# A change to a kernel

A Trainium2 kernel in raw Bass. Each change is traced through the code before it is run; then its result is given, and at the end why.

## The inputs

From the reference program:

~~~python
kernel_name = 'mk_adaln_d1_jaxref_r4_ba4b26'
_drawn_inputs = setup_inputs
def setup_inputs(seed: int=0):
    np.random.seed(seed)
    _w = jnp.asarray
    def _L0_attn_setup():
        import jax, jax.numpy as jnp
        import numpy as np
        NUM_HEADS = 16
        key = jax.random.key(seed)
        k1, k2, k3, k4 = jax.random.split(key, 4)
        B, N, D = (4, 512, 256)
        inputs = jax.random.normal(k1, (B, N, D), dtype=jnp.float32)
        w_in = jax.random.normal(k2, (3 * D, D), dtype=jnp.float32) * D ** (-0.5)
        w_out = jax.random.normal(k3, (D, D), dtype=jnp.float32) * D ** (-0.5)
        b_out = jax.random.normal(k4, (D,), dtype=jnp.float32) * 0.02
        return {'inputs': inputs, 'w_in': w_in, 'w_out': w_out, 'b_out': b_out}
    _L0_attn_in = _L0_attn_setup()
    def _L0_ffn_setup():
        import jax, jax.numpy as jnp
        import numpy as np
        DIM = 256
        def _reference_tuple_inner(x, W_r, W_k, W_v, mu_r, mu_k):
            B, T, C = x.shape
            x_prev = jnp.concatenate([jnp.zeros((B, 1, C), x.dtype), x[:, :-1, :]], axis=1)
            xr = mu_r * x + (1.0 - mu_r) * x_prev
            xk = mu_k * x + (1.0 - mu_k) * x_prev
            r = jax.nn.sigmoid(jnp.einsum('btc,dc->btd', xr, W_r))
            k = jnp.einsum('btc,dc->btd', xk, W_k)
            k_act = jnp.square(jax.nn.relu(k))
            out = r * jnp.einsum('btc,dc->btd', k_act, W_v)
            new_state = x[:, -1, :]
            return (out, new_state)
        key = jax.random.key(seed)
        ks = jax.random.split(key, 6)
        B, T, C = (8, 512, DIM)
        x = jax.random.normal(ks[0], (B, T, C), dtype=jnp.float32)
        s = 1.0 / np.sqrt(C)
        W_r = jax.random.uniform(ks[1], (C, C), jnp.float32, -s, s)
        W_k = jax.random.uniform(ks[2], (C, C), jnp.float32, -s, s)
        W_v = jax.random.uniform(ks[3], (C, C), jnp.float32, -s, s)
        mu_r = jax.random.uniform(ks[4], (C,), jnp.float32)
        mu_k = jax.random.uniform(ks[5], (C,), jnp.float32)
        return {'x': x, 'W_r': W_r, 'W_k': W_k, 'W_v': W_v, 'mu_r': mu_r, 'mu_k': mu_k}
    _L0_ffn_in = _L0_ffn_setup()
    _L0_c = _w((lambda *s: np.random.randn(*s).astype(np.float32) * 0.05)(8, 256))
    _L0_wmod = _w((lambda *s: np.random.randn(*s).astype(np.float32) * 0.05)(256, 6 * 256) * 256 ** (-0.5))
    _d = {'L0_attn_inputs': _L0_attn_in['inputs'], 'L0_attn_w_in': _L0_attn_in['w_in'], 'L0_attn_w_out': _L0_attn_in['w_out'], 'L0_attn_b_out': _L0_attn_in['b_out'], 'L0_ffn_W_r': _L0_ffn_in['W_r'], 'L0_ffn_W_k': _L0_ffn_in['W_k'], 'L0_ffn_W_v': _L0_ffn_in['W_v'], 'L0_ffn_mu_r': _L0_ffn_in['mu_r'], 'L0_ffn_mu_k': _L0_ffn_in['mu_k'], 'L0_c': _L0_c, 'L0_wmod': _L0_wmod}
    _x0 = _d['L0_attn_inputs']
    _d['L0_attn_inputs'] = jax.random.normal(jax.random.fold_in(jax.random.key(seed), 1), (8, 1024, 256), dtype=_x0.dtype)
    del _x0
    return _d
def setup_inputs(seed=0):
    import zlib
    import numpy as np
    out = dict(_drawn_inputs(seed))
    spreads = {}
    factors = {'L0_attn_b_out': 25.454,
     'L0_ffn_W_r': 8.0,
     'L0_ffn_W_k': 3.02,
     'L0_ffn_W_v': 2.769,
     'L0_ffn_mu_r': 8.0,
     'L0_ffn_mu_k': 5.006}
    for name, (base, spread) in spreads.items():
        noise = np.random.default_rng([zlib.crc32(name.encode()), seed]).standard_normal(out[name].shape)
        drawn = base * np.exp(spread * noise) if base else spread * noise
        out[name] = jnp.asarray(drawn.astype(out[name].dtype))
    for name, factor in factors.items():
        out[name] = (out[name] * factor).astype(out[name].dtype)
    return out
~~~

## The kernel

This version passes the check below. Parts that the changes do not touch are left out, as marked.

~~~python
from contextlib import ExitStack
import concourse.bass as bass
from concourse import mybir
F32 = mybir.dt.float32
F32R = mybir.dt.float32r
BF16 = mybir.dt.bfloat16
I32 = mybir.dt.int32
ALU = mybir.AluOpType
ACT = mybir.ActivationFunctionType
AX_X = mybir.AxisListType.X
P = 128
B, N, D, H = 8, 1024, 256, 16
HD = D // H
KC = D // P
NT = N // P
G = 4
HALF = 512
QT = 256
STEPS = 12
COL_BANKS, ROW_BANKS = 2, 4
EPS = 1e-5
SCALE = float(HD) ** -0.5
MASKED = -3.0e38
Q_PARTS = (0, 0, 1)
K_PARTS = (0, 1, 0)
ROWS = len(Q_PARTS) * HD
MROWS = 2
ROW_TILE = 64
MAX_AT = ROW_TILE - MROWS
FILL = 2 * 2 * len(Q_PARTS) * 16
PLACED = 2 * MROWS * 16
COL_STEPS = [(P * j, HALF, j) for j in range(4)] + [(max(HALF, P * j), N, j) for j in range(NT)]
DIAGONAL = [t for t, (q0, _, j) in enumerate(COL_STEPS) if q0 == P * j]
def bank_heads(width):
    return ((0, 2), (1, 3)) if width <= QT else ((0,), (1,), (2,), (3,))
COL_HEADS = [bank_heads(q1 - q0) for q0, q1, _ in COL_STEPS]
COL_FIRST = [sum(len(n) for n in COL_HEADS[:t]) for t in range(STEPS + 1)]
COLS = COL_FIRST[STEPS]
def row_units():
    units = []
    for i in range(NT):
        spans = [(0, P * (i + 1))] if i < 4 else [(0, HALF), (HALF, P * (i + 1))]
        for second, (k0, k1) in enumerate(spans):
            units += [(i, heads, k0, k1, second) for heads in bank_heads(k1 - k0)]
    return units
ROW_UNITS = row_units()
FIRST_HALF = sum(1 for u in ROW_UNITS if u[0] < 4)
MT0 = 20
ORDER = ROW_UNITS[:MT0] + ["mt0"] + ROW_UNITS[MT0:]
MT1 = len(ORDER)
UNITS = MT1 + 1
PER_STEP = [4, 4, 4, 4, 5, 2, 4, 4, 2, 4, 2, 2]
assert sum(PER_STEP) == len(ORDER)
V_EARLY, V_STEPS, QK_STEPS, T_STEPS = (7, 9), (0, 3), (4, 5, 7, 8), (3, 5, 7, 9)
BACK_UNITS = ("out", "norm", "recept", "key", "value")
BACK_STEPS = dict(zip(BACK_UNITS, (2, 6, 10, 11, 13)))
BACK_END = 16
TAIL_START = (8, 11, 15, 18)
TAIL_TICKS = TAIL_START[-1] + BACK_END - STEPS
W_QK, W_V, W_R, W_K, W_F, W_O = 0, 1024, 1536, 2048, 2560, 3072
W_FIXED, W_ALL = 3072, 3584
def build(nc, x, w_in_t, w_out_t, b_out, w_r_t, w_k_t, w_v_t, mu_r, mu_k, c_t, wmod, out):
    x_tiles = x.rearrange("b (t p) c -> b p t c", p=P)
    out_tiles = out.rearrange("b (t p) c -> b p t c", p=P)
    def wait(eng, sem, value):
        if not (isinstance(value, int) and value <= 0):
            eng.wait_ge(sem, value)
    with ExitStack() as ctx:
        def sb(name, shape, dt=F32):
            return ctx.enter_context(nc.sbuf_tensor(name, shape, dt))
        def ps(name, shape, dt=F32):
            return ctx.enter_context(nc.psum_tensor(name, shape, dt))
        def sem(name):
            return ctx.enter_context(nc.semaphore(name))
        passed = {name: sem(f"passed_{name}") for name in ("sp", "pool", "dve")}
        def wait_apart(eng, name, semaphore, value):
            if not (isinstance(value, int) and value <= 0):
                eng.wait_ge(semaphore, value)
                eng.sem_inc(passed[name], 1)
# ... lines 80 to 82 left out
        dense_ps = ps("dense_ps", [P, 2, QT])
# ... lines 84 to 91 left out
        mod_t = sb("mod_t", [P, B * 8])
# ... lines 93 to 95 left out
        q_stack = [sb(f"q_stack{i}", [P, 2, G // 2, HALF], F32R) for i in range(2)]
        k_stack = [sb(f"k_stack{i}", [P, 2, G // 2, HALF], F32R) for i in range(2)]
        q_parts = [sb(f"q_part{i}", [P, N], F32R) for i in range(2)]
        k_parts = [sb(f"k_part{i}", [P, N], F32R) for i in range(2)]
        v_ones = sb("v_ones", [P, NT, H, HD, 2])
        weights = sb("weights", [P, 2, G, HALF])
        max_a = sb("max_a", [P, NT, G])
        max_b = sb("max_b", [P, 4, G])
        max_parts = [sb(f"max_parts{i}", [P, P], F32R) for i in range(2)]
        max_rows = [sb(f"max_rows{i}", [2 * MROWS * 8, P], F32R) for i in range(2)]
        val_out = [sb(f"val_out{i}", [P, HALF]) for i in range(2)]
        att = sb("att", [P, KC, N])
        sums = [sb(f"sums{i}", [P, G * HALF // 32]) for i in range(2)]
        recips = sb("recips", [P, KC, HALF])
# ... lines 110 to 119 left out
        h_full = sb("h_full", [P, KC, QT])
# ... lines 121 to 128 left out
        rstd_c = sb("rstd_c", [P, 2])
        shift_c = sb("shift_c", [P, 2])
        xn_c = sb("xn_c", [P, 2, D])
# ... lines 132 to 140 left out
        gate_rows = nc.dram_tensor("gate_rows", (B, 3 * D), F32, kind="Internal").ap()
        recip_rows = [nc.dram_tensor(f"recip_rows{i}", (H, HALF), F32, kind="Internal").ap() for i in range(2)]
# ... lines 143 to 159 left out
        max_chain = sem("max_chain")
        max_split = sem("max_split")
# ... lines 162 to 176 left out
        rstd_a_done = sem("rstd_a_done")
        shift_a_done = sem("shift_a_done")
        xn_a_done = sem("xn_a_done")
        kinds = ("transposed", "qk", "v") + BACK_UNITS
        ready = {k: sem(f"ready_{k}") for k in kinds}
        free = {k: sem(f"free_{k}") for k in kinds}
        h_lo_done = sem("h_lo_done")
        part1_done = sem("part1_done")
        gates_att_in = sem("gates_att_in")
        gates_mix_in = sem("gates_mix_in")
        out_stored_tail = sem("out_stored_tail")
        xq_in = [sem(f"xq_in{i}") for i in range(2)]
        xb_done = sem("xb_done")
# ... lines 190 to 198 left out
        shift_c_done = sem("shift_c_done")
        xn_c_done = sem("xn_c_done")
# ... lines 201 to 220 left out
        gate_out = att_n[0:B].rearrange("p k n -> p (k n)")[:, 0:3 * D].rearrange("p (a n) -> p a n", a=3)
        def attends(kind):
            return kind in ("start", "second", "mid", "last")
        def fronts(kind):
            return kind in ("first", "start", "second", "mid")
        def backs(kind):
            return kind in ("second", "mid", "last", "drain")
        def has_rows(kind, s):
            return fronts(kind) if s == G - 1 else attends(kind)
        def has_late(kind, s):
            return backs(kind) if s == 0 else attends(kind)
        def pipeline(eng, body, after_first=None):
            body(-1, "first")
            if after_first:
                after_first()
            body(0, "start")
            body(1, "second")
            for b in range(2, B - 1):
                body(b, "mid")
            body(B - 1, "last")
            body(B, "drain")
        def timeline(b, kind):
            if kind == "drain":
                for t in range(TAIL_TICKS):
                    at = [(b - 1, G - 1, t + STEPS)] + [(b, s, t + STEPS - TAIL_START[s]) for s in range(G)]
                    yield 0, t, [(bb, s, u) for bb, s, u in at if 0 <= u < BACK_END]
                return
            for s in range(G):
                for t in range(STEPS):
                    at = []
                    if s > 0 and backs(kind):
                        at.append((b, s - 1, t + STEPS))
                    if s == 0 and kind in ("mid", "last"):
                        at.append((b - 1, G - 1, t + STEPS))
                    if backs(kind):
                        at.append((b, s, t))
                    if kind == "last" and s == G - 1:
                        at += [(b + 1, ss, t - TAIL_START[ss]) for ss in range(G)]
                    yield s, t, [(bb, ss, u) for bb, ss, u in at if 0 <= u < BACK_END]
        def exp_index(b, s, c):
            return b * (COLS * G) + (COLS * s + c)
        def bank_of(position, period, banks):
            if position >= banks:
                return position % banks, banks
            last = max(p for p in range(period) if p % banks == position)
            return position, position + period - last
        def val_index(b, s, t):
            return b * (STEPS * G) + (STEPS * s + t)
        def unit_index(b, s, u):
            return b * (UNITS * G) + (UNITS * (s + 1) + u)
        def quarters(b, s):
            return b * G + (s - G)
        def front_unit(b, kind, s, t):
            if s == 0 and attends(kind):
                if t in V_STEPS:
                    k = 2 + V_STEPS.index(t)
                    return "v", k, b * 4 + (k + 1)
                if t in QK_STEPS:
                    k = QK_STEPS.index(t)
                    return "qk", 4 + k, b * 8 + (4 + k + 1)
            if s == 1 and fronts(kind) and t in T_STEPS:
                k = T_STEPS.index(t)
                return "transposed", k, b * 4 + (4 + k + 1)
            if s == G - 1 and fronts(kind) and t in V_EARLY:
                k = V_EARLY.index(t)
                return "v", k, b * 4 + (4 + k + 1)
            if s == 2 and fronts(kind) and t in QK_STEPS:
                k = QK_STEPS.index(t)
                return "qk", k, b * 8 + (8 + k + 1)
            return None
        def back_unit(bb, s, u):
            for name, step in BACK_STEPS.items():
                if u == step:
                    return name, quarters(bb, s) + 1
            return None
        def dense_units(b, kind):
            units = []
            for s, t, at in timeline(b, kind):
                f = front_unit(b, kind, s, t)
                if f:
                    units.append((s, t, f[0], f[2]))
                for item in at:
                    u = back_unit(*item)
                    if u and item[0] < B:
                        units.append((s, t, *u))
            return units
        BEFORE = {"start": "first", "second": "start", "mid": "second", "last": "mid", "drain": "last"}
        def row_groups(t):
            first = sum(PER_STEP[:t])
            units = list(range(first, first + PER_STEP[t]))
            return units[:2], units[2:]
        def residual(bb, s):
            return xa[:, 2 * s:2 * s + 2, :] if bb == B else xq[s % 2][:]
        def recept_of(bb, s):
            return h_full[:] if bb == B and s % 2 else mix_out[:]
        def relu_of(bb):
            return xn_a[:] if bb == B else k_relu[:]
        def dense_of(bb, s):
            return row_ps[s][:].rearrange("p (a n) -> p a n", a=2) if bb == B else dense_ps[:]
# ... lines 320 to 336 left out
            def store_gates():
                sp.wait_ge(gates_done, 1)
                sp.dma_start(gate_rows, gate_out.rearrange("p a n -> p (a n)")).then_inc(gate_stored, 16)
                sp.wait_ge(gate_stored, 16)
            def hold(semaphore, value):
                wait_apart(sp, "sp", semaphore, value)
# ... lines 343 to 355 left out
            def place_max(stack, half):
                for part in range(MROWS):
                    for odd in range(2):
                        row, lo = ROW_TILE * odd + MAX_AT + part, 8 * (2 * part + odd)
                        sp.dma_start(stack[row:row + 1, half].rearrange("p g n -> p (g n)").bitcast(F32),
                                     max_rows[half][lo:lo + 8, :].bitcast(F32)).then_inc(max_placed[half], 16)
            def place_values(b, s, half):
                hold(val_copied, b * (2 * G) + (2 * s + half + 1))
                cols = slice(HALF * half, HALF * (half + 1))
                sp.dma_start(att[64 * (s % 2):64 * (s % 2) + 64, s // 2, cols],
                             val_out[half][0:P:2, :]).then_inc(att_placed[half], 16)
                sp.dma_start(sums[half][32 * s:32 * s + 32, :],
                             val_out[half][1:P:32, :]).then_inc(att_placed[half], 16)
            def spread_recips(b, half):
                hold(recip_done, b * 2 + (half + 1))
                sp.dma_start(recip_rows[half].rearrange("h n -> (h n)").rearrange("(p n) -> p n", p=P),
                             sums[half][:]).then_inc(recip_stored[half], 16)
                hold(recip_stored[half], b * 16 + 16)
                hold(att_done, b * 2 + half)
                for c in range(KC):
                    rows = recip_rows[half][8 * c:8 * c + 1, :]
                    sp.dma_start(recips[:, c, :], bass.AP(tensor=rows.tensor, offset=rows.offset,
                                                          ap=[[HALF, 8], [0, HD], [1, HALF]])
                                 ).then_inc(recip_in[half], 16)
            def load_residual(b, s):
                hold(out_stored[s % 2], (b * 2 + (s // 2 - 2)) * 16)
                sp.dma_start(xq[s % 2][:], x_tiles[b - 1:b, :, 2 * s:2 * s + 2, :]).then_inc(xq_in[s % 2], 16)
            def store_tail(s):
                sp.wait_ge(out_done, quarters(B, s) + 1)
                sp.dma_start(out_tiles[B - 1:B, :, 2 * s:2 * s + 2, :], residual(B, s)).then_inc(out_stored_tail, 16)
            def load_gates(b):
                hold(xb_done, b * G)
                sp.dma_start(gates_att[:].rearrange("p a n -> p (a n)"),
                             gate_rows[b:b + 1, 0:2 * D].partition_broadcast(P)).then_inc(gates_att_in, 16)
            def load_mix_gate(b):
                hold(out_done, quarters(b, 0))
                sp.dma_start(gates_mix[:], gate_rows[b - 1:b, 2 * D:3 * D].partition_broadcast(P)
                             ).then_inc(gates_mix_in, 16)
# ... lines 394 to 437 left out
        def _(pool):
# ... lines 439 to 456 left out
            def fill_ones():
                pool.wait_ge(setup_done, 3)
                nc.gpsimd.memset(v_ones[:], 1.0).then_inc(ones_done, 1)
                pool.wait_ge(ones_done, 1)
            def rstd(var, mv, out_t, shift, mv_done, var_done, rstd_done, shift_done, xn_done, count):
                wait_apart(pool, "pool", mv_done, count)
                wait(pool, xn_done, count - 1)
                nc.gpsimd.tensor_scalar(shift[:], mv[:, :, 0], -1.0, None, ALU.mult)
                nc.gpsimd.tensor_scalar(var[:], mv[:, :, 1], EPS, None, ALU.add).then_inc(var_done, 1)
                pool.wait_ge(var_done, count)
                nc.gpsimd.tensor_tensor(out_t[:], var[:], neg_half[:], ALU.pow).then_inc(rstd_done, 1)
                pool.wait_ge(rstd_done, count)
                nc.gpsimd.tensor_tensor(shift[:], shift[:], out_t[:], ALU.mult).then_inc(shift_done, 1)
            def select(b, s, t):
                wait_apart(pool, "pool", exp_done, exp_index(b, s, COL_FIRST[t + 1]))
                w = weights[:, t % 2, :, 0:P]
                nc.gpsimd.affine_select(out=w, in_=w, compare_op=ALU.is_ge, fill=0.0, base=0,
                                        pattern=[[0, G], [1, P]], channel_multiplier=-1).then_inc(sel_done, 1)
            def front(b, kind, s, t):
                if s == 1 and fronts(kind) and t + 1 in T_STEPS:
                    k = T_STEPS.index(t + 1)
                    rstd(var_a, mv_a, rstd_a, shift_a, mv_a_done, var_a_done, rstd_a_done, shift_a_done, xn_a_done,
                         b * 4 + (4 + k + 1))
                unit = front_unit(b, kind, s, t - 2)
                if unit and unit[0] == "transposed":
                    _, k, count = unit
                    cols = slice(QT * k, QT * (k + 1))
                    pool.wait_ge(free["transposed"], count)
                    nc.gpsimd.tensor_tensor(h_lo[:, :, cols], h_full[:], h_hi[:, :, cols].bitcast(F32),
                                            ALU.subtract).then_inc(h_lo_done, 1)
            def gate_out_weights(b):
                pool.wait_ge(gates_att_in, (b + 1) * 16)
                pool.wait_ge(ready["transposed"], b * 4 + (8 if b < B - 1 else 4))
                wait(pool, w_out_done, b)
                g = gates_att[:, 0:1, :].broadcast_to([P, KC, D])
                nc.gpsimd.tensor_tensor(gated[:], w_out[:], g, ALU.mult).then_inc(w_gated, 1)
                pool.wait_ge(w_gated, b + 1)
                wait(pool, ready["out"], b * G)
                hi, lo = (w[:, W_O:W_ALL].rearrange("p (k n) -> p k n", k=KC) for w in (w_hi, w_lo))
                nc.gpsimd.tensor_copy(hi, gated[:]).then_inc(w_out_hi_done, 1)
                pool.wait_ge(w_out_hi_done, b + 1)
                nc.gpsimd.tensor_tensor(lo, gated[:], hi.bitcast(F32), ALU.subtract).then_inc(w_out_done, 1)
            def back(b, s, u):
# ... lines 500 to 535 left out
                if u == 15:
                    if s == 0:
                        pool.wait_ge(gates_mix_in, b * 16)
                    pool.wait_ge(free["value"], q + 1)
                    gh = gates_mix[:].rearrange("p (a n) -> p a n", a=1).broadcast_to([P, 2, D])
                    nc.gpsimd.tensor_tensor(recept_of(b, s), recept_of(b, s), gh, ALU.mult).then_inc(scaled_done, 1)
                    if not tail:
                        pool.wait_ge(scaled_done, q + 1)
                        nc.gpsimd.tensor_tensor(xr, xr, mix_out[:], ALU.add).then_inc(out_done, 1)
                        pool.wait_ge(out_done, q + 1)
                        nc.gpsimd.dma_start(out_tiles[b - 1:b, :, 2 * s:2 * s + 2, :], xr
                                            ).then_inc(out_stored[s % 2], 16)
            def body(b, kind):
                for s, t, at in timeline(b, kind):
                    front(b, kind, s, t)
                    for item in at:
                        back(*item)
                    if t == 6 and s == G - 1 and attends(kind):
                        gate_out_weights(b)
                    if attends(kind) and t in DIAGONAL:
                        select(b, s, t)
            pipeline(nc.gpsimd, body, fill_ones)
        @block.scalar
        def _(act):
            act.wait_ge(cond_loaded, 32)
            nc.scalar.activation(c_tanh, c_sb, ACT.Tanh, scale=0.5).then_inc(tanh_done, 1)
            act.wait_ge(w_loaded, 80)
            nc.scalar.activation(w_hi[:, 0:W_FIXED], w_raw, ACT.Copy).then_inc(w_hi_done, 1)
            act.wait_ge(setup_done, 3)
            def fill_first_keys():
                for half in range(2):
                    act.wait_ge(free["qk"], 2 * (half + 1))
                    cols = slice(HALF * half, HALF * (half + 1))
                    for r, part in enumerate(K_PARTS):
                        for odd in range(2):
                            at = ROW_TILE * odd + HD * r
                            nc.scalar.dma_start(k_stack[0][at:at + HD, half].bitcast(F32),
                                                k_parts[part][32 * odd:32 * odd + 32, cols].bitcast(F32)
                                                ).then_inc(stack_filled[0][half], 16)
            def exps(b, s, t, c):
                q0, q1, _ = COL_STEPS[t]
                heads = COL_HEADS[t][c - COL_FIRST[t]]
                n = len(heads)
                act.wait_ge(cols_ready, exp_index(b, s, c) + 1)
                if c == COL_FIRST[t]:
                    wait(act, val_done, val_index(b, s, t) - 1)
                bank, _ = bank_of(COLS * s + c, COLS * G, COL_BANKS)
                nc.scalar.activation(weights[:, t % 2, heads[0]:heads[-1] + 1:2, 0:q1 - q0],
                                     col_ps[bank][:, 0:n * (q1 - q0)].rearrange("p (h q) -> p h q", h=n),
                                     ACT.Exp, scale=SCALE).then_inc(exp_done, 1)
            def copy_values(b, s, half):
                act.wait_ge(val_done, val_index(b, s, 12 if half else 4))
                wait(act, att_placed[half], (b * G + s) * 32)
                nc.scalar.activation(val_out[half][:], val_ps[:], ACT.Copy).then_inc(val_copied, 1)
            def front(b, kind, s, t):
                unit = front_unit(b, kind, s, t - 1)
                if not unit:
                    return
                name, k, count = unit
                act.wait_ge(ready[name], count)
                if name == "v":
                    if k == 0:
                        act.wait_ge(ones_done, 1)
                    last_use = val_index(b, 0, 0) if k >= 2 else val_index(b, G, 0)
                    wait(act, val_done, last_use - (6 - 2 * k if k < 3 else 0))
                    nc.scalar.activation(v_ones[:, 2 * k:2 * k + 2, :, :, 0],
                                         dense_ps[:].rearrange("p a (h d) -> p a h d", h=H), ACT.Copy
                                         ).then_inc(free["v"], 1)
                if name == "qk":
                    if k % 4 == 0:
                        for i in range(2):
                            for half in range(2):
                                wait(act, stack_filled[i][half], (b * 2 + (1 if s == 0 else 2)) * FILL)
                    side, half = (q_parts, k_parts)[k % 2], k % 4 // 2
                    nc.scalar.activation(side[0][:, HALF * half:HALF * (half + 1)], dense_flat, ACT.Copy
                                         ).then_inc(part1_done, 1)
                if name == "transposed":
                    wait(act, h_lo_done, count - 1)
                    mod = mod_t[:, 8 * (b + 1):8 * (b + 1) + 4]
                    for c in range(KC):
                        nc.scalar.activation(h_full[:, c, :], dense_ps[:, c, :], ACT.Identity,
                                             bias=mod[:, c:c + 1], scale=mod[:, 2 + c:3 + c])
                    for c in range(KC):
                        last = nc.scalar.activation(h_hi[:, c, QT * k:QT * (k + 1)], dense_ps[:, c, :],
                                                    ACT.Identity, bias=mod[:, c:c + 1], scale=mod[:, 2 + c:3 + c])
                    last.then_inc(free["transposed"], 1)
            def normalise(src, rstd, shift, dst, shift_done, done, count):
                act.wait_ge(shift_done, count)
                for i in range(2):
                    last = nc.scalar.activation(dst[:, i, :], src[:, i, :], ACT.Identity, bias=shift[:, i:i + 1],
                                                scale=rstd[:, i:i + 1])
                last.then_inc(done, 1)
            def normalise_next(b, kind, s, t):
                if s == 1 and fronts(kind) and t + 1 in T_STEPS:
                    k = T_STEPS.index(t + 1)
                    count = b * 4 + (4 + k + 1)
                    wait(act, ready["transposed"], count - 1)
                    normalise(xa[:, 2 * k:2 * k + 2, :], rstd_a, shift_a, xn_a, shift_a_done, xn_a_done, count)
            def empty_dense(b, s, u):
                q = quarters(b, s)
                if u == 7:
                    act.wait_ge(ready["norm"], q + 1)
                    dense = dense_of(b, s)
                    mod = mod_t[:, 8 * b - 4:8 * b]
                    for c in range(KC):
                        last = nc.scalar.activation(h2[s % 2][:, c, 1:1 + QT], dense[:, c, :], ACT.Identity,
                                                    bias=mod[:, c:c + 1], scale=mod[:, 2 + c:3 + c])
                    last.then_inc(free["norm"], 1)
                if u == 11:
                    act.wait_ge(ready["recept"], q + 1)
                    wait(act, out_done, q - 1 if b == B and s else q)
                    nc.scalar.activation(recept_of(b, s), dense_of(b, s), ACT.Tanh, scale=0.5).then_inc(free["recept"], 1)
                if u == 12:
                    act.wait_ge(ready["key"], q + 1)
                    nc.scalar.activation(relu_of(b), dense_of(b, s), ACT.Relu).then_inc(free["key"], 1)
            def split(b, s, u):
                q = quarters(b, s)
                if u == 1:
                    act.wait_ge(att_done, b * 2 - (1 if s < 2 else 0))
                    wait(act, ready["out"], q)
                    nc.scalar.activation(o_hi[:], att_n[:, :, QT * s:QT * (s + 1)], ACT.Copy).then_inc(o_hi_done, 1)
                if u == 5:
                    wait(act, ready["norm"], q)
                    normalise(residual(b, s), rstd_c, shift_c, xn_c, shift_c_done, xn_c_done, q + 1)
                if u == 9:
                    wait(act, ready["key"], q)
                    for m in range(2):
                        act.wait_ge(mixed_done, q * 2 + (m + 1))
                        nc.scalar.activation(mix_hi[:, m], mixed[:, m], ACT.Copy).then_inc(mix_hi_done, 1)
                if u == 12:
                    act.wait_ge(free["key"], q + 1)
                    wait(act, ready["value"], q)
                    nc.scalar.activation(k_sq[:], relu_of(b), ACT.Square)
                    nc.scalar.activation(k_hi[:], relu_of(b), ACT.Square).then_inc(k_hi_done, 1)
            def body(b, kind):
                for s, t, at in timeline(b, kind):
                    if kind == "first" and (s, t) == (G - 1, 0):
                        fill_first_keys()
                    front(b, kind, s, t)
                    for item in at:
                        empty_dense(*item)
                    for c in range(COL_FIRST[t], COL_FIRST[t + 1]) if attends(kind) else ():
                        exps(b, s, t, c)
                    if t == 0 and has_late(kind, s):
                        copy_values(*((b - 1, G - 1) if s == 0 else (b, s - 1)), 1)
                    if t == 4 and attends(kind):
                        copy_values(b, s, 0)
                    for item in at:
                        split(*item)
                    normalise_next(b, kind, s, t)
            pipeline(nc.scalar, body)
        @block.vector
        def _(dve):
            dve.wait_ge(tanh_done, 1)
            nc.vector.scalar_tensor_tensor(c_silu, c_tanh, 1.0, c_sb, ALU.add, ALU.mult).then_inc(setup_chain, 1)
            dve.wait_ge(setup_chain, 1)
            nc.vector.tensor_scalar(c_silu, c_silu, 0.5, None, ALU.mult).then_inc(silu_done, 1)
            for i in range(2):
                for odd in range(2):
# ... lines 695 to 697 left out
            dve.wait_ge(w_hi_done, 1)
            nc.vector.tensor_tensor(w_lo[:, 0:W_FIXED], w_raw, w_hi[:, 0:W_FIXED].bitcast(F32), ALU.subtract).then_inc(setup_done, 1)
            dve.wait_ge(mod_ready, 1)
            gate_in = dense_flat[0:B, :]
# ... lines 702 to 710 left out
            def gates():
                nc.vector.tensor_scalar(gate_abs, gate_val, -1.0, None, ALU.mult).then_inc(setup_chain, 1)
                nc.vector.tensor_scalar(gate_sgn, gate_val, 0.0, 2.0, ALU.is_ge, ALU.mult).then_inc(setup_chain, 1)
                dve.wait_ge(setup_chain, 4)
                nc.vector.tensor_tensor(gate_abs, gate_abs, gate_val, ALU.max).then_inc(setup_chain, 1)
                dve.wait_ge(setup_chain, 5)
                nc.vector.tensor_scalar(gate_abs, gate_abs, 0.25, None, ALU.max).then_inc(setup_chain, 1)
                nc.vector.tensor_scalar(gate_sgn, gate_sgn, -1.0, None, ALU.add).then_inc(setup_chain, 1)
                dve.wait_ge(setup_chain, 7)
                nc.vector.tensor_tensor(gate_val, gate_abs, gate_sgn, ALU.mult).then_inc(setup_chain, 1)
                dve.wait_ge(setup_chain, 8)
                dve.wait_ge(small_loaded, 64)
# ... lines 723 to 726 left out
            def maximum(b, s, u):
                at = unit_index(b, s, u)
                bank = row_ps[bank_of(UNITS * ((s + 1) % G) + u, UNITS * G, ROW_BANKS)[0]]
                dve.wait_ge(rows_ready, at + 1)
                if u == MT1 or ORDER[u] == "mt0":
                    half = int(u == MT1)
                    wait(dve, max_placed[half], (b * G + (s + 1)) * PLACED)
                    nc.vector.tensor_copy(max_rows[half][:], bank[0:2 * MROWS * 8, 0:P]).then_inc(max_done, 1)
                    return
                i, heads, k0, k1, second = ORDER[u]
                first = 2 * (heads[0] % 2) + heads[0] // 2
                dest = (max_b[:, i - 4] if second else max_a[:, i])[:, first:first + len(heads)]
                nc.vector.reduce_max(dest, bank[:, 0:len(heads) * (k1 - k0)].rearrange(
                    "p (h k) -> p h k", h=len(heads)), AX_X).then_inc(max_done, 1)
                if u == FIRST_HALF - 1:
                    split_max(b, s, 0, at + 1)
                if u == MT1 - 1:
                    split_max(b, s, 1, at + 1)
            def split_max(b, s, half, upto):
                chain = b * (3 * G) + (3 * (s + 1) + half)
                dve.wait_ge(max_done, upto)
                src = max_a[:, 4 * half:4 * half + 4]
                parts = max_parts[half]
                if half:
                    nc.vector.tensor_tensor(src, src, max_b[:], ALU.max).then_inc(max_chain, 1)
                    chain = chain + 1
                    dve.wait_ge(max_chain, chain)
                hi, lo = (parts[:, 16 * part:16 * part + 16].rearrange("p (g i) -> p i g", g=G)
                          for part in range(MROWS))
                nc.vector.tensor_scalar(hi, src, -1.0, None, ALU.mult).then_inc(max_chain, 1)
                dve.wait_ge(max_chain, chain + 1)
                nc.vector.scalar_tensor_tensor(lo, src, -1.0, hi.bitcast(F32), ALU.mult,
                                               ALU.subtract).then_inc(max_split, 1)
            def layernorm_stats(src, stats, mv, stats_done, mv_done, shift_done, count):
                wait(dve, shift_done, count - 1)
                for i in range(2):
                    last = nc.vector.bn_stats(stats[:, i, :], src[:, i, :])
                last.then_inc(stats_done, 1)
                wait_apart(dve, "dve", stats_done, count)
                for i in range(2):
                    last = nc.vector.bn_aggr(mv[:, i, :], stats[:, i, :])
                last.then_inc(mv_done, 1)
            def front(b, kind, s, t):
                if not (s == 1 and fronts(kind)):
                    return
                if t + 2 in T_STEPS:
                    k = T_STEPS.index(t + 2)
                    if k == 0:
                        dve.wait_ge(xa_in, b * 16 + 32)
                    layernorm_stats(xa[:, 2 * k:2 * k + 2, :], stats_a, mv_a, stats_a_done, mv_a_done, shift_a_done,
                                    b * 4 + (4 + k + 1))
            def rest_of_qk(b, kind, s, t):
                unit = front_unit(b, kind, s, t - 1)
                if unit and unit[0] == "qk":
                    _, k, count = unit
                    side, half = (q_parts, k_parts)[k % 2], k % 4 // 2
                    cols = slice(HALF * half, HALF * (half + 1))
                    dve.wait_ge(part1_done, count)
                    nc.vector.tensor_tensor(side[1][:, cols], dense_flat, side[0][:, cols].bitcast(F32),
                                            ALU.subtract).then_inc(free["qk"], 1)
            def reciprocals(b, half):
                dve.wait_ge(att_placed[half], b * (32 * G) + 32 * G)
                nc.vector.reciprocal(sums[half][:], sums[half][:]).then_inc(recip_done, 1)
            def empty_dense(b, s, u):
                q = quarters(b, s)
                if u == 3:
                    xr = residual(b, s)
                    dve.wait_ge(xb_done, q + 1)
                    dve.wait_ge(ready["out"], q + 1)
                    nc.vector.tensor_tensor(xr, xr, dense_of(b, s), ALU.add).then_inc(free["out"], 1)
                if u == 14:
                    dve.wait_ge(ready["value"], q + 1)
                    wait(dve, out_done, q - 1 if b == B and s else q)
                    nc.vector.scalar_tensor_tensor(recept_of(b, s), recept_of(b, s), 1.0, dense_of(b, s), ALU.add, ALU.mult
                                                   ).then_inc(free["value"], 1)
            def mix(b, s, u, m):
                q = quarters(b, s)
                if u == 8:
                    if m == 0:
                        dve.wait_ge(diff_done, q + 1)
                        wait(dve, mix_lo_done, q * 2)
                    for c in range(KC):
                        last = nc.vector.scalar_tensor_tensor(
                            mixed[:, m, c, :], h2_diff[:, c, :], mus[:, m, c:c + 1],
                            h2[s % 2][:, c, 0:QT], ALU.mult, ALU.add)
                    last.then_inc(mixed_done, 1)
            def back(b, s, u):
# ... lines 814 to 816 left out
                if u == 0 and s in ((0, 2) if tail else (0, 1)):
                    half = int(s > 0)
                    dve.wait_ge(recip_in[half], b * 32)
                    wait(dve, o_lo_done, quarters(b, 0) - (0 if half else 2))
                    cols = slice(HALF * half, HALF * (half + 1))
                    nc.vector.tensor_tensor(att_n[:, :, cols], att[:, :, cols], recips[:], ALU.mult
                                            ).then_inc(att_done, 1)
                if tail and u == 2:
                    dve.wait_ge(o_hi_done, q + 1)
                    nc.vector.tensor_tensor(o_lo[:], att_n[:, :, QT * s:QT * (s + 1)], o_hi[:].bitcast(F32),
                                            ALU.subtract).then_inc(o_lo_done, 1)
                if tail and u == 13:
                    dve.wait_ge(k_hi_done, q + 1)
                    nc.vector.tensor_tensor(k_lo[:], k_sq[:], k_hi[:].bitcast(F32), ALU.subtract).then_inc(k_lo_done, 1)
                if tail and u == 15:
                    dve.wait_ge(scaled_done, q + 1)
                    nc.vector.tensor_tensor(xr, xr, recept_of(b, s), ALU.add).then_inc(out_done, 1)
                if u == 4:
                    dve.wait_ge(free["out"], q + 1)
                    layernorm_stats(xr, stats_c, mv_c, stats_c_done, mv_c_done, shift_c_done, q + 1)
            def body(b, kind):
                for s, t, at in timeline(b, kind):
                    if kind == "first" and (s, t) == (G - 1, 0):
                        gates()
                    early, late = row_groups(t) if has_rows(kind, s) else ([], [])
                    if t == 0 and attends(kind):
                        maximum(b, s - 1, MT1)
                    for u in early[:1]:
                        maximum(b, s, u)
                    rest_of_qk(b, kind, s, t)
                    for item in at:
                        empty_dense(*item)
                    for u in early[1:]:
                        maximum(b, s, u)
                    for item in at:
                        mix(*item, 0)
# ... lines 853 to 864 left out
        def _(pe):
# ... lines 866 to 878 left out
            def stack_at(stack, rows, head, n0, n1):
                half = n0 // HALF
                return stack[rows, half, head // 2, n0 - HALF * half:n1 - HALF * half]
            def score_columns(b, s, t, c):
# ... lines 883 to 886 left out
                for i in range(len(pair[0])):
                    for odd, heads in enumerate(pair):
                        bank, ago = bank_of(COLS * s + c + odd, COLS * G, COL_BANKS)
                        if i == 0:
                            wait(pe, exp_done, exp_index(b, s, c + odd) + (1 - ago))
                        rows = slice(ROW_TILE * odd, ROW_TILE * (odd + 1))
                        last = nc.tensor.matmul(col_ps[bank][:, i * (q1 - q0):(i + 1) * (q1 - q0)],
# ... lines 894 to 898 left out
            def row_bank(b, s, u):
                number, ago = bank_of(UNITS * ((s + 1) % G) + u, UNITS * G, ROW_BANKS)
                wait(pe, max_done, unit_index(b, s, u) + (1 - ago))
                return row_ps[number]
            def turn_max(b, s, u):
                half = int(u == MT1)
                bank = row_bank(b, s, u)
                pe.wait_ge(max_split, b * (2 * G) + (2 * (s + 1) + half + 1))
                nc.tensor.transpose(bank[:, 0:P], max_parts[half][:].bitcast(F32), ident[:]).then_inc(rows_ready, 1)
            def row_pair(b, s, u):
                if u in (0, FIRST_HALF):
# ... lines 910 to 956 left out
            def product(dst, a_hi, a_lo, b_hi, b_lo):
                for c in range(KC):
                    nc.tensor.matmul(dst, a_hi(c), b_hi(c), start=(c == 0), stop=False)
                    nc.tensor.matmul(dst, a_hi(c), b_lo(c), start=False, stop=False)
                    last = nc.tensor.matmul(dst, a_lo(c), b_hi(c), start=False, stop=(c == KC - 1))
                return last
            def w(part, at, n, lo=0, hi=None):
                return lambda c: part[:, at + c * n + lo:at + c * n + (n if hi is None else hi)]
            def qk_unit(chunk, k):
                side, half = k % 2, k // 2
                at = D * side + P * chunk
                cols = slice(HALF * half, HALF * (half + 1))
                return product(dense_flat, w(w_hi, W_QK, 512, at, at + P), w(w_lo, W_QK, 512, at, at + P),
                               lambda c: h_hi[:, c, cols], lambda c: h_lo[:, c, cols])
            def transposes(dense, src):
                for i in range(2):
                    for c in range(KC):
                        last = nc.tensor.transpose(dense[:, c, P * i:P * (i + 1)], src[:, i, P * c:P * (c + 1)],
                                                   ident[:])
                return last
            def tokens_times(dense, a_hi, a_lo, at):
                for i in range(2):
                    cols = slice(P * i, P * (i + 1))
                    last = product(dense[:, i, :], lambda c: a_hi[:, c, cols], lambda c: a_lo[:, c, cols],
                                   w(w_hi, at, D), w(w_lo, at, D))
                return last
            def front(unit):
                name, k, count = unit
                if name == "v":
                    for i in range(2):
                        cols = slice(P * (2 * k + i), P * (2 * k + i + 1))
                        last = product(dense_ps[:, i, :], lambda c: h_hi[:, c, cols], lambda c: h_lo[:, c, cols],
                                       w(w_hi, W_V, D), w(w_lo, W_V, D))
                if name == "qk":
                    if k == 0:
                        pe.wait_ge(h_lo_done, (count - 1) // 2 + 4)
                    last = qk_unit(k // 4, k % 4)
                if name == "transposed":
                    pe.wait_ge(xn_a_done, count)
                    last = transposes(dense_ps[:], xn_a)
                last.then_inc(ready[name], 1)
# ... lines 998 to 1030 left out
            def row_scores(b, s, units):
                for u in units:
                    if ORDER[u] == "mt0":
                        turn_max(b, s, u)
                    elif (u - (u > MT0)) % 2 == 0:
                        row_pair(b, s, u)
# ... lines 1037 to 1039 left out
                def claim_dense():
                    if before[0]:
                        pe.wait_ge(free[before[0][2]], before[0][3])
                    before[0] = dense.pop(0)
# ... lines 1044 to 1067 left out
def kernel(**inputs):
# ... lines 1069 to 1087 left out
    args = [nc.dram_tensor(f"in_{n}", a.shape, F32, kind="ExternalInput").ap() for n, a in arrays.items()]
    out = nc.dram_tensor("out", (B, N, D), F32, kind="ExternalOutput").ap()
# ... lines 1090 to 1093 left out
~~~

## The check

Each version is built for the chip and then run in the instruction-level simulator with its race detector on. The run must end, and the outputs must be finite and agree with the reference within bounds. A version can fail by a data race, a semaphore race, a deadlock, NaN or inf, wrong values, a read of memory that it has not written, or a refusal by the build. The simulator fills memory that was never written with NaN and refuses most reads of bytes that still belong to an earlier tile. The race detector takes semaphore waits and drains, with what follows from them, as order. Queue order serves between TensorE's matmuls and transposes, except in the row-tile case below; on another engine it does not order a compute instruction's write after an earlier compute instruction's read, whatever the distance. It also counts as data races, when nothing orders them, two engines on one PSUM bank and 32-partition quadrant, reads included; two matmuls from different row tiles of one tiling mode into one bank and quadrant; and two Pool instructions in which different Q7 cores both read or both write the same 16 partitions, the cores being counted from each operand's start partition. A wait on an engine's compute instruction covers its earlier compute instructions. Most reads of SBUF or PSUM bytes last written under another tensor's name are refused, padding included.

## Change 1, to the kernel above

~~~diff
--- before.py
+++ after.py
@@ -29,6 +29,7 @@
 MAX_AT = ROW_TILE - MROWS
 FILL = 2 * 2 * len(Q_PARTS) * 16
 PLACED = 2 * MROWS * 16
+MAX_COLS = (32, 48, 64)
 COL_STEPS = [(P * j, HALF, j) for j in range(4)] + [(max(HALF, P * j), N, j) for j in range(NT)]
 DIAGONAL = [t for t, (q0, _, j) in enumerate(COL_STEPS) if q0 == P * j]
 def bank_heads(width):
@@ -99,8 +100,6 @@
         k_parts = [sb(f"k_part{i}", [P, N], F32R) for i in range(2)]
         v_ones = sb("v_ones", [P, NT, H, HD, 2])
         weights = sb("weights", [P, 2, G, HALF])
-        max_a = sb("max_a", [P, NT, G])
-        max_b = sb("max_b", [P, 4, G])
         max_parts = [sb(f"max_parts{i}", [P, P], F32R) for i in range(2)]
         max_rows = [sb(f"max_rows{i}", [2 * MROWS * 8, P], F32R) for i in range(2)]
         val_out = [sb(f"val_out{i}", [P, HALF]) for i in range(2)]
@@ -180,6 +179,7 @@
         kinds = ("transposed", "qk", "v") + BACK_UNITS
         ready = {k: sem(f"ready_{k}") for k in kinds}
         free = {k: sem(f"free_{k}") for k in kinds}
+        h_hi_done = sem("h_hi_done")
         h_lo_done = sem("h_lo_done")
         part1_done = sem("part1_done")
         gates_att_in = sem("gates_att_in")
@@ -610,15 +610,11 @@
                     nc.scalar.activation(side[0][:, HALF * half:HALF * (half + 1)], dense_flat, ACT.Copy
                                          ).then_inc(part1_done, 1)
                 if name == "transposed":
-                    wait(act, h_lo_done, count - 1)
                     mod = mod_t[:, 8 * (b + 1):8 * (b + 1) + 4]
-                    for c in range(KC):
-                        nc.scalar.activation(h_full[:, c, :], dense_ps[:, c, :], ACT.Identity,
-                                             bias=mod[:, c:c + 1], scale=mod[:, 2 + c:3 + c])
                     for c in range(KC):
                         last = nc.scalar.activation(h_hi[:, c, QT * k:QT * (k + 1)], dense_ps[:, c, :],
                                                     ACT.Identity, bias=mod[:, c:c + 1], scale=mod[:, 2 + c:3 + c])
-                    last.then_inc(free["transposed"], 1)
+                    last.then_inc(h_hi_done, 1)
             def normalise(src, rstd, shift, dst, shift_done, done, count):
                 act.wait_ge(shift_done, count)
                 for i in range(2):
@@ -626,8 +622,8 @@
                                                 scale=rstd[:, i:i + 1])
                 last.then_inc(done, 1)
             def normalise_next(b, kind, s, t):
-                if s == 1 and fronts(kind) and t + 1 in T_STEPS:
-                    k = T_STEPS.index(t + 1)
+                if s == 1 and fronts(kind) and t in T_STEPS:
+                    k = T_STEPS.index(t)
                     count = b * 4 + (4 + k + 1)
                     wait(act, ready["transposed"], count - 1)
                     normalise(xa[:, 2 * k:2 * k + 2, :], rstd_a, shift_a, xn_a, shift_a_done, xn_a_done, count)
@@ -648,15 +644,17 @@
                 if u == 12:
                     act.wait_ge(ready["key"], q + 1)
                     nc.scalar.activation(relu_of(b), dense_of(b, s), ACT.Relu).then_inc(free["key"], 1)
+            def between(b, s, u):
+                q = quarters(b, s)
+                if u == 6:
+                    wait(act, ready["norm"], q)
+                    normalise(residual(b, s), rstd_c, shift_c, xn_c, shift_c_done, xn_c_done, q + 1)
             def split(b, s, u):
                 q = quarters(b, s)
                 if u == 1:
                     act.wait_ge(att_done, b * 2 - (1 if s < 2 else 0))
                     wait(act, ready["out"], q)
                     nc.scalar.activation(o_hi[:], att_n[:, :, QT * s:QT * (s + 1)], ACT.Copy).then_inc(o_hi_done, 1)
-                if u == 5:
-                    wait(act, ready["norm"], q)
-                    normalise(residual(b, s), rstd_c, shift_c, xn_c, shift_c_done, xn_c_done, q + 1)
                 if u == 9:
                     wait(act, ready["key"], q)
                     for m in range(2):
@@ -674,7 +672,13 @@
                     front(b, kind, s, t)
                     for item in at:
                         empty_dense(*item)
-                    for c in range(COL_FIRST[t], COL_FIRST[t + 1]) if attends(kind) else ():
+                    units = range(COL_FIRST[t], COL_FIRST[t + 1]) if attends(kind) else ()
+                    for c in units[:2]:
+                        exps(b, s, t, c)
+                    for item in at:
+                        between(*item)
+                    normalise_next(b, kind, s, t)
+                    for c in units[2:]:
                         exps(b, s, t, c)
                     if t == 0 and has_late(kind, s):
                         copy_values(*((b - 1, G - 1) if s == 0 else (b, s - 1)), 1)
@@ -682,7 +686,6 @@
                         copy_values(b, s, 0)
                     for item in at:
                         split(*item)
-                    normalise_next(b, kind, s, t)
             pipeline(nc.scalar, body)
         @block.vector
         def _(dve):
@@ -735,7 +738,9 @@
                     return
                 i, heads, k0, k1, second = ORDER[u]
                 first = 2 * (heads[0] % 2) + heads[0] // 2
-                dest = (max_b[:, i - 4] if second else max_a[:, i])[:, first:first + len(heads)]
+                half = i // 4
+                at = MAX_COLS[half + second] + 4 * first + i % 4
+                dest = max_parts[half][:, at:at + 4 * len(heads) - 3:4].bitcast(F32)
                 nc.vector.reduce_max(dest, bank[:, 0:len(heads) * (k1 - k0)].rearrange(
                     "p (h k) -> p h k", h=len(heads)), AX_X).then_inc(max_done, 1)
                 if u == FIRST_HALF - 1:
@@ -745,18 +750,19 @@
             def split_max(b, s, half, upto):
                 chain = b * (3 * G) + (3 * (s + 1) + half)
                 dve.wait_ge(max_done, upto)
-                src = max_a[:, 4 * half:4 * half + 4]
                 parts = max_parts[half]
+                whole = parts[:, MAX_COLS[0]:MAX_COLS[0] + 16].bitcast(F32)
                 if half:
-                    nc.vector.tensor_tensor(src, src, max_b[:], ALU.max).then_inc(max_chain, 1)
+                    spans = parts[:, MAX_COLS[1]:MAX_COLS[1] + 32].bitcast(F32)
+                    nc.vector.reduce_max(whole, spans.rearrange("p (n c) -> p c n", n=2), AX_X).then_inc(max_chain, 1)
                     chain = chain + 1
                     dve.wait_ge(max_chain, chain)
-                hi, lo = (parts[:, 16 * part:16 * part + 16].rearrange("p (g i) -> p i g", g=G)
-                          for part in range(MROWS))
-                nc.vector.tensor_scalar(hi, src, -1.0, None, ALU.mult).then_inc(max_chain, 1)
-                dve.wait_ge(max_chain, chain + 1)
-                nc.vector.scalar_tensor_tensor(lo, src, -1.0, hi.bitcast(F32), ALU.mult,
-                                               ALU.subtract).then_inc(max_split, 1)
+                pairs = parts[:, 0:64].bitcast(F32).rearrange("p (n c) -> p c n", n=2)[:, 0:16, :]
+                with nc.allow_low_precision("each output is one part of two, rounded as a part"):
+                    nc.vector.tensor_reduce(parts[:, 0:16], whole.rearrange("p (c n) -> p c n", n=1), AX_X, ALU.max,
+                                            negate=True).then_inc(max_chain, 1)
+                    dve.wait_ge(max_chain, chain + 1)
+                    nc.vector.tensor_reduce(parts[:, 16:32], pairs, AX_X, ALU.add, negate=True).then_inc(max_split, 1)
             def layernorm_stats(src, stats, mv, stats_done, mv_done, shift_done, count):
                 wait(dve, shift_done, count - 1)
                 for i in range(2):
@@ -775,8 +781,17 @@
                         dve.wait_ge(xa_in, b * 16 + 32)
                     layernorm_stats(xa[:, 2 * k:2 * k + 2, :], stats_a, mv_a, stats_a_done, mv_a_done, shift_a_done,
                                     b * 4 + (4 + k + 1))
-            def rest_of_qk(b, kind, s, t):
+            def rest_of_front(b, kind, s, t):
                 unit = front_unit(b, kind, s, t - 1)
+                if unit and unit[0] == "transposed":
+                    _, k, count = unit
+                    mod = mod_t[:, 8 * (b + 1):8 * (b + 1) + 4]
+                    dve.wait_ge(h_hi_done, count)
+                    wait(dve, h_lo_done, count - 1)
+                    for c in range(KC):
+                        last = nc.vector.tensor_scalar(h_full[:, c, :], dense_ps[:, c, :], mod[:, 2 + c:3 + c],
+                                                       mod[:, c:c + 1], ALU.mult, ALU.add)
+                    last.then_inc(free["transposed"], 1)
                 if unit and unit[0] == "qk":
                     _, k, count = unit
                     side, half = (q_parts, k_parts)[k % 2], k % 4 // 2
@@ -843,7 +858,7 @@
                         maximum(b, s - 1, MT1)
                     for u in early[:1]:
                         maximum(b, s, u)
-                    rest_of_qk(b, kind, s, t)
+                    rest_of_front(b, kind, s, t)
                     for item in at:
                         empty_dense(*item)
                     for u in early[1:]:
~~~

### Trace

1. The hunks, in order.
- `MAX_COLS = (32, 48, 64)`: column bases inside `max_parts`.
- `max_a`, `max_b` removed; SBUF shrinks.
- `h_hi_done` added, one semaphore.
- ACT `front`, transposed: the `h_full` writes and the `h_lo_done` wait go; the last instruction increments `h_hi_done` in place of `free["transposed"]`.
- `normalise_next`: from the tick before the PE transposes to the same tick.
- `between`: `xn_c` normalise moves from u=5 to u=6.
- ACT body: first two exps, then `between` and `normalise_next`, then the other exps.
- `maximum`: destination is now strided columns of `max_parts[half]`.
- `split_max`: three reductions inside `max_parts`.
- `rest_of_front` on DVE: writes `h_full` from `dense_ps`, increments `free["transposed"]`.

2. Column arithmetic of `maximum`. `at = MAX_COLS[half + second] + 4 * first + i % 4`. Rows i<4 give half 0, second 0: base 32, columns 32..47. Rows i=4..7 give base 48 for the first span and 64 for the second: columns 48..79. The slice `at:at + 4 * len(heads) - 3:4` has two elements for two heads (at, at+4) and one for one head. Heads (0,2) give first=0, (1,3) give 2; single heads 0,1,2,3 give 0,2,1,3. Every g, i pair is hit at 4g+i, which is the old `(g i)` layout. Each i>=4 has two spans covering all heads, so all 32 columns 48..79 are written before the split. Highest column 79 is below 128.

3. Arithmetic of `split_max`. Half 1: `spans` is columns 48:80, `n=2, c=16`, so the reduction over n takes max(48+c, 64+c) into 32+c. Then `parts[:, 0:16]` gets the negated max of one element, which is -max rounded to F32R. `pairs` views 0:64 as n=2, c=32, and `[:, 0:16, :]` keeps columns c and 32+c: hi and max. The negated sum is -(hi+max) = -max-hi, the former `lo`. With one element or a sum, negating input or output gives the same result. The values hold.

4. Counts there. Half 0: one `max_chain` and one `max_split`; half 1: two and one. With k finished steps, half 0 waits for 3k+1; half 1 starts from 3k+1, waits 3k+2, then 3k+3. The formula still fits, and each read-after-write has its wait: `max_done, upto` for the partial maxima, `max_chain` for `whole` and for hi.

5. Does a partial maximum now race with PE? `turn_max` transposes all 128 columns of `max_parts[half]`, and columns 32..79 are now written long before the split. Half 0 is written by u=0..11 (FIRST_HALF = 2+2+4+4 = 12) and transposed at u=20. The next write is unit 0 of the next step, after `dve.wait_ge(rows_ready, at + 1)`, whose count includes the earlier "mt0". Half 1 is written by units from 12 on except "mt0", and transposed at MT1=41; the next step begins with `maximum(b, s - 1, MT1)`, waiting for that transpose's `rows_ready`, before any i>=4 unit. Between these, mt0 reads buffer 0 while buffer 1 is written. Closed by `rows_ready`.

6. DVE's own write after its read. The last reader of columns 32..47 increments `max_split`; PE waits for it in `turn_max`, then increments `rows_ready`, which DVE waits for. Reads of 48..79 finish before `max_chain` is waited on. Ordered without relying on the queue.

7. First writer of the unused columns. The transpose of the whole `max_parts` existed before, so columns 80..127 keep whatever initial write they had; that line is left out. The initial write versus the new early writes to 32..79: the first reduction waits for PE scores, which descend from q/k parts emptied by ACT after `act.wait_ge(setup_done, 3)`. An initial write by DVE before its `setup_done` increment is covered; one elsewhere is in unseen lines. Columns past 31 land in transposed rows that `bank[0:2 * MROWS * 8, 0:P]` does not copy.

8. Operand legality. Reductions along the free dimension on VectorE from PSUM or SBUF are ordinary; one PSUM input each. The F32R outputs stand under `allow_low_precision`. `tensor_scalar` reads `dense_ps` with two [P,1] F32 pointers; the Trainium skill's scalar operand page requires that two pointers share a dtype, and both are `mod_t`. Scale `2+c` is multiplied, shift `c` added, as in the ACT form; `h_lo` = `h_full` - `h_hi` absorbs a rounding difference.

9. Transposed handshake, first unit (b=-1, k=0, count 1). PE transposes at t=3 and increments `ready`; ACT at t=4 reads `dense_ps`, writes `h_hi`, sets `h_hi_done` to 1; DVE at t=4 waits `h_hi_done` 1, reads the bank, writes `h_full`, sets `free` to 1; Pool at t=5 waits `free` 1, writes `h_lo`. At k=1 DVE (t=6) waits `h_lo_done` 1, which protects `h_full`. The PSUM page of the Trainium skill makes even ACT and DVE reads of one bank and quadrant collide; here `dve.wait_ge(h_hi_done, count)` separates them, and PE's next claim waits for `free`, covering both.

10. ACT lost `wait(act, h_lo_done, count - 1)`. Can it overwrite `h_hi` while Pool reads it? Within a block each k has its own 256 columns. Across blocks, qk k=0 at s=2 has count 8b+9, so PE waits `(8b+8)//2 + 4 = 4b+8` on `h_lo_done`: all of that block's subtractions. The next block's `ready["transposed"]` comes from PE after that, and ACT waits for it. This also covers PE's reads of `h_hi`. Closed.

11. `mod_t` on DVE. The setup that fills it is partly left out. If DVE fills it, its later `mv_a_done` increment passes through Pool, ACT, PE and back as `h_hi_done`, and a wait on an instruction covers earlier ones. In the tail ACT writes `h_full` under `recept_of`; its `ready["recept"]` descends from PE, which waited on `free["transposed"]` and `h_lo_done`. Ordered.

12. Moved normalise: PE at t=3 waits `xn_a_done`, and ACT now produces it at t=3 after up to two exps. Producer side: Pool's `rstd` at t=2, DVE stats at t=1. Pool waits `xn_done, count - 1`, from ACT two ticks before the transposes, so Pool at t=4 waits ACT at t=3. No loop there. In the b=-1 block there are no exps.

13. Cycle through scores? ACT's two exps at t need the first column pair of t. With COL_BANKS=2 that pair needs only exps before it, and a second pair needs exps of the first, which ACT issues before normalising. At t=3 only two units exist. So the order is live if PE issues the first pair before its dense unit; the PE body is left out, and this stays the open point. The printed lines show no dense unit placed before the pair.

14. `between`, u=6. Stats at DVE u=4; PE's norm unit is u=6. ACT waits `ready["norm"]` q, the previous quarter, and `shift_c_done` q+1. In the tail, ACT's `empty_dense` before it waits for units of an earlier tick (norm 6 at 7, recept 10 at 11, key 11 at 12) and, at 11, for `out_done` of an earlier quarter. `residual` is changed at u=3 and next at u=15, so u=6 reads the same values. Live.

15. DVE waiting earlier on ACT: `rest_of_front` at t+1 needs ACT's `front`, the first item of ACT's tick, behind exps of tick t. PE can finish tick t's columns without DVE's tick t+1 maxima. No printed cycle.

16. Weighing. No printed line gives a race, a wrong count or wrong values. The riskiest new accesses are the partial maxima in `max_parts`, closed by `dve.wait_ge(rows_ready, at + 1)`. The residual risk is a deadlock if the unseen PE tick puts its dense unit ahead of the first column pair. The forecast is that it passes.

Verdict before the run: it passes the check (chance of passing: 75 in 100).

### Result

The version deadlocked.

~~~text
DeadlockException: Deadlock detected!
simulate(): machine quiescent with 45 timeline(s) still parked — deadlock:
  core 0 I-13149: parked on SemWait { wait: SyncWait { sync_type: semaphore, id: 122, ant_name: Some("max_done"), wait_mode: sem_ge_imm, wait_value: Some(13), wait_reg: None }, receive_overhead_ns: 29 }
  core 0 I-2111: parked on SemWait { wait: SyncWait { sync_type: semaphore, id: 128, ant_name: Some("exp_done"), wait_mode: sem_ge_imm, wait_value: Some(4), wait_reg: None }, receive_overhead_ns: 8 }
  core 0 I-4305: parked on SemWait { wait: SyncWait { sync_type: semaphore, id: 149, ant_name: Some("ready_v"), wait_mode: sem_ge
~~~

## Trying a fix

The first parked wait, `max_done` at 13, is `row_bank` for unit 16 of the first row step (16 + 1 - 4), so PE lacks the maximum of unit 12. Between units 11 and 12 DVE runs `split_max(b, s, 0, at + 1)`. The change reassigns `at`, formerly the unit index 11, to the column 32 + 4 * 3 + 3 = 47. DVE therefore waits for `max_done` 48 where 12 was due, and never reaches unit 12. Pool at `exp_done` 4 (its first `select`) and ACT at `ready_v` (value cut off) are stuck behind PE. The half 1 call has the same slip: column 79 gives 80 in place of 41 in the first step, and a count too low to order anything in later steps. A separate name for the column restores both calls; passing another count to each call would mend them one by one.

~~~diff
--- before.py
+++ after.py
@@ -740,6 +740,6 @@
                 first = 2 * (heads[0] % 2) + heads[0] // 2
                 half = i // 4
-                at = MAX_COLS[half + second] + 4 * first + i % 4
-                dest = max_parts[half][:, at:at + 4 * len(heads) - 3:4].bitcast(F32)
+                col = MAX_COLS[half + second] + 4 * first + i % 4
+                dest = max_parts[half][:, col:col + 4 * len(heads) - 3:4].bitcast(F32)
                 nc.vector.reduce_max(dest, bank[:, 0:len(heads) * (k1 - k0)].rearrange(
                     "p (h k) -> p h k", h=len(heads)), AX_X).then_inc(max_done, 1)
~~~

`at` stays the unit index, so the splits wait for 12 and 41 in the first step and for their own last maximum in every later one. Columns, semaphore counts and buffer space stay as they were. The deadlock came before any attention step, so it may hide a second fault: a cycle between the moved normalisations and the left-out PE order, or a race on `max_parts` with its unseen initial write. The printed waits order the rest, so a pass is likely. Chance of passing: 87 in 100.

The patched version passed the check.

The run confirms the renamed column and shows no second fault in the simulator; the patched version was not run on a chip. The patch cures the fault and gives up nothing of the change. One phrase is false, "a count too low to order anything in later steps": at b=0, s=0 the value 80, where 83 is due, still covers units 0 to 37. That unit 16 calls `row_bank` rests on left-out lines of `row_pair`; the printed wait there gives the reported 13.

## Why change 1 failed

The deciding rule comes from the code: an engine cannot wait for an increment that it issues later. In the printed code only DVE's instructions in `maximum` raise `max_done`. Before the change `at` kept the value of `unit_index(b, s, u)`, so `at + 1` named the maximum just issued. A chip would hang as well (not run); the Trainium skill's page on hangs lists unsatisfiable semaphore waits as a cause.

The trace in hindsight. Step 2 computed the new `at` (32..47, then 48..79) without noticing that the name already held the unit index and is read again below in `split_max(b, s, 0, at + 1)`. Step 4 recounted `max_chain` and `max_split` but accepted `max_done, upto` as the covering wait with no number, so its claim that each read-after-write has its wait is false. Putting in u=11 exposes it, and both lines are printed.

The weighing in step 16, which found no wrong count on any printed line, rests on that same unchecked count and is false; step 6 uses only `max_split`, `rows_ready` and `max_chain`, and stands. From the second row step (b=0, s=0) on, the constants 48 and 80 would be too small (54 and 83 are needed), so the wait would not have covered the last partial maxima; no run shows that.

Step 13 looked for a deadlock between PE and ACT. The patched version keeps that order of exps and normalise and ends, so the suspicion was no fault in the simulator.

To carry over. When a change assigns a local name inside an existing function, look for an earlier meaning of that name and every later read of it. Recompute semaphore wait values passed through it with real numbers.
